# A change to a kernel

A Trainium2 kernel in raw Bass. Each change is traced through the code before it is run; then its result is given, and at the end why.

## The inputs

The reference program's inputs, by name, type and shape:

~~~text
L0_attn_inputs: float32 [4, 2048, 256]
L0_attn_rotation_params: float32 [16, 16]
L0_attn_entangle_params: float32 [16, 16]
L0_ffn_W_r: float32 [256, 256]
L0_ffn_W_k: float32 [256, 256]
L0_ffn_W_v: float32 [256, 256]
L0_ffn_mu_r: float32 [256]
L0_ffn_mu_k: float32 [256]
L1_attn_wq: float32 [256, 256]
L1_attn_wk: float32 [256, 256]
L1_attn_wv: float32 [256, 256]
L1_attn_w1: float32 [1024, 256]
L1_attn_b1: float32 [1024]
L1_attn_w2: float32 [256, 1024]
L1_attn_b2: float32 [256]
L1_attn_g1: float32 [256]
L1_attn_be1: float32 [256]
L1_attn_g2: float32 [256]
L1_attn_be2: float32 [256]
L1_ffn_w_gate: int32 [768, 256]
L1_ffn_w_up: int32 [768, 256]
L1_ffn_w_down: int32 [256, 768]
~~~

## The kernel

This version passes the check below. Parts that the changes do not touch are left out, as marked.

~~~python
import concourse.bass as bass
from concourse import mybir
from concourse.alu_op_type import AluOpType as ALU
from contextlib import ExitStack
F32, BF16, I32 = mybir.dt.float32, mybir.dt.bfloat16, mybir.dt.int32
ACT = mybir.ActivationFunctionType
AX = mybir.AxisListType
P = 128
B, T, C = 4, 2048, 256
EPS = 1e-5
H, D = 16, 16
NHD = B * H
BB = T // P
NB = B * BB
BANK = 512
QC = T // BANK
GH = P // D
GROUPS = NHD // GH
HALVES = 2 * BB
SLOTS = 3
AHEAD = 3
ROUNDS = QC
# ... lines 23 to 26 left out
ROWS_QK = BIAS + PARTS
SAFE = 75.0
PROBS = 4
N = 512
NC = B * T // N
CB = T // N
K4 = N // P
KC = C // P
F1, F2 = 1024, 768
M1, M2 = F1 // P, F2 // P
HG, DG = 4, 32
# ... lines 38 to 47 left out
class Chain:
    def __init__(self, eng, sem, base=0):
        self.eng, self.sem, self.base, self.n = eng, sem, base, 0
    def done(self, ins):
        ins.then_inc(self.sem, 1)
        self.n += 1
    def wait(self):
        self.eng.wait_ge(self.sem, self.base + self.n)
    def link(self, ins):
        self.done(ins)
        self.wait()
# ... lines 59 to 63 left out
def softmax_attention(nc, x_in, rot, ent, floats, ints, rows, weight_mem, row_mem, ident, heads_out):
    with ExitStack() as ctx:
        sb = lambda n, s, d=F32: ctx.enter_context(nc.sbuf_tensor(n, s, d))
        sem = lambda n: ctx.enter_context(nc.semaphore(n))
# ... lines 68 to 90 left out
        ps = ctx.enter_context(nc.psum_tensor("ps", [P, 8, BANK], F32))
        SCORES = [ps[:, 2 * s:2 * s + 2, :].rearrange("p a n -> p (a n)") for s in range(SLOTS)]
        ACC = ps[:, 6, :]
        TURN = ps[:, 7, :]
        TURNB = TURN.bitcast(BF16)
# ... lines 96 to 110 left out
        MAX_STEPS = 5
        SPLIT_STEPS = 4
# ... lines 113 to 115 left out
        def _(sp):
            for dst, src in ((rot_row, rot), (ent_row, ent)):
                sp.dma_start(dst[:, :], src.rearrange("h d -> (h d)").partition_broadcast(P)).then_inc(rot_loaded, 16)
            for dst, src in ((rot_col, rot), (ent_col, ent)):
                for half in range(KC):
                    sp.dma_start(dst[:, half:half + 1], src[half * GH:(half + 1) * GH, :].rearrange("h d -> (h d)").unsqueeze(1)).then_inc(rot_loaded, 16)
# ... lines 122 to 174 left out
        def _(pool):
# ... lines 176 to 182 left out
            def inverse_std(b):
                pool.wait_ge(var_ready, b + 1)
                pool.tensor_tensor(rstd[:, :], ve[:, :], neghalf[:, :], ALU.pow).then_inc(rstd_ready, 1)
# ... lines 186 to 196 left out
        def _(pe):
# ... lines 198 to 202 left out
            def turn_round(group, r):
                pe.wait_ge(round_staged, group * ROUNDS + r + 1)
                for k in range(QC):
                    last = nc.tensor.transpose(TURN[:, k * P:(k + 1) * P], staged[:, k, :], ident[:, :])
                last.then_inc(round_full, 1)
            def half_scores(i, slot, buf):
                j, half = i // 2, i % 2
                for n in range(2):
                    q0 = half * T // 2 + n * BANK
                    last = nc.tensor.matmul(SCORES[slot][:, n * BANK:(n + 1) * BANK], kT[buf][0:ROWS_QK, j * P:(j + 1) * P],
                                            qT[buf][0:ROWS_QK, q0:q0 + BANK], start=True, stop=True)
                last.then_inc(scores_ready, 1)
            def general_scores(head, group, e):
# ... lines 216 to 220 left out
                with pe.If(general > 0):
# ... lines 222 to 230 left out
                    for r in range(2):
                        pe.wait_ge(max_free, head * MAX_USES + BB * QC + r + 1)
                        for k in range(BB // 2):
                            last = nc.tensor.transpose(TURNB[:, k * P:(k + 1) * P], max_split[:, r * BB // 2 + k, :], identb[:, :])
                        last.then_inc(max_full, 1)
# ... lines 236 to 252 left out
            def group_of_heads(group, last_group):
                first = group * GH * HALVES
                for e in range(GH):
                    head, buf, last = group * GH + e, e % 2, last_group and e == GH - 1
                    nxt, nxt_group, nxt_e = head + 1, group + (e + 1) // GH, (e + 1) % GH
                    for j in range(BB):
# ... lines 259 to 275 left out
                        for half in range(2):
# ... lines 277 to 280 left out
                            pe.wait_ge(exps_done, first + last_use(at) + 1)
# ... lines 282 to 292 left out
        def _(act):
            with act.Fori(0, GROUPS) as group:
                for at in range(GH * HALVES):
                    j, half = at // 2, at % 2
# ... lines 297 to 299 left out
                    nc.scalar.activation(probs[:, j % PROBS, half * T // 2:(half + 1) * T // 2], SCORES[slot_of(at)], ACT.Exp).then_inc(exps_done, 1)
        @block.vector
        def _(dve):
# ... lines 303 to 318 left out
            def norm(b):
                ch = Chain(dve, norm_step, b * 2)
                x = lambda k: xs[:, b * BB + k, :]
                dve.wait_ge(x_loaded[b], 16)
                for k in range(BB):
                    ins = V.bn_stats(stats[:, k, :], x(k))
                ch.link(ins)
                for k in range(BB):
                    ins = V.bn_aggr(mv[:, k, :], stats[:, k, :])
                ch.link(ins)
                V.tensor_scalar(ve[:, :], mv[:, :, 1], EPS, None, ALU.add).then_inc(var_ready, 1)
                dve.wait_ge(rstd_ready, b + 1)
                for k in range(BB):
                    ins = V.tensor_scalar(x(k), x(k), mv[:, k, 0:1], rstd[:, k:k + 1], ALU.subtract, ALU.mult)
                ins.then_inc(normed, 1)
                dve.wait_ge(normed, b + 1)
            def split_round(group, r):
                ch = Chain(dve, split_step, (group * ROUNDS + r) * SPLIT_STEPS)
# ... lines 337 to 342 left out
                V.tensor_scalar(qk[:, 1, :], TURN, k_factor[:, bass.ds(group, 1)], None, ALU.mult).then_inc(round_read, 1)
# ... lines 344 to 347 left out
                ch.link(V.tensor_tensor(cut(2), qk[:, :, :], cut(1), ALU.subtract))
                dve.sem_inc(parts_ready, 1)
            def bounds(group):
                ch = Chain(dve, bound_step, group * 4)
                x = xs[:, bass.ds(group // KC * BB, BB), bass.ds(group % KC * P, P)].rearrange("p k (h d) -> p h k d", h=GH)
                w = weights_of_group(group)
                ch.link(V.tensor_tensor(weighted[:, :, :, :], x, x, ALU.mult))
                ch.link(V.tensor_tensor(weighted[:, :, :, :], weighted[:, :, :, :], w, ALU.mult))
                ch.link(V.tensor_reduce(bound[:, :, :], weighted[:, :, :, :], AX.X, ALU.add, apply_absolute_value=True))
                V.tensor_reduce(widest[:, 0, :], bound[:, :, :], AX.X, ALU.max).then_inc(bound_ready, 1)
                dve.wait_ge(widest_ready, group + 1)
                ch.link(V.tensor_scalar(flags[:, bass.ds(group * GH, GH)], widest[:, 1, :], SAFE, None, ALU.is_gt))
                dve.sem_inc(flags_ready, 1)
            def weights_of_group(group):
                half = group % KC
                w = rot_row[:, half * GH * D:(half + 1) * GH * D] if isinstance(half, int) else rot_row[:, bass.ds(half * GH * D, GH * D)]
                return w.rearrange("p (h d) -> p h d", h=GH).unsqueeze(2).broadcast_to([P, GH, BB, D])
            def prepare(head, group, e):
                buf = e % 2
                if not (isinstance(head, int) and head < 2):
# ... lines 368 to 371 left out
                with dve.If(general > 0):
# ... lines 373 to 377 left out
                    ch = Chain(dve, max_step, head * MAX_STEPS)
                    rest, rest2, cut = neg_max[:, :, 0], neg_max[:, :, 1], max_split[:, :, BIAS:BIAS + PARTS]
                    ch.link(V.tensor_reduce(rest, chunk_max[:, :, :], AX.X, ALU.max, negate=True))
                    ch.link(V.tensor_copy(cut[:, :, 0], rest))
                    ch.link(V.tensor_tensor(rest2, rest, cut[:, :, 0], ALU.subtract))
                    ch.link(V.tensor_copy(cut[:, :, 1], rest2))
                    ch.link(V.tensor_tensor(cut[:, :, 2], rest2, cut[:, :, 1], ALU.subtract))
# ... lines 385 to 398 left out
            def finish(head, group, e):
# ... lines 400 to 408 left out
                if not (isinstance(head, int) and head < 2):
                    dve.wait_ge(heads_stored[e % 2], (group * (GH // 2) + e // 2) * 16)
                V.tensor_tensor(dst, turned[:, :, :, 0:D], recip[:, :, :].unsqueeze(3).broadcast_to([P, QC, QC, D]), ALU.mult).then_inc(result_read, 1)
# ... lines 412 to 416 left out
            def group_of_heads(group, last_group):
                for e in range(GH):
# ... lines 419 to 421 left out
                    if isinstance(group, int) and group == 0 and ROUNDS < e < ROUNDS + B:
                        norm(e - ROUNDS)
                    if last_group and e == 1:
                        dve.wait_ge(weights_loaded, 48)
                        here = weight_mem[:, FLOAT_COLS:]
                        V.tensor_scalar(here, here.bitcast(I32), DEQUANT, None, ALU.mult).then_inc(weights_ready, 1)
                    if not (last_group and e == GH - 1):
                        prepare(head + 1, group + (e + 1) // GH, (e + 1) % GH)
                    if e == ROUNDS and not last_group:
                        bounds(group + 1)
                    finish(head, group, e)
            group_of_heads(0, False)
            with dve.Fori(1, GROUPS - 1) as group:
# ... lines 435 to 450 stand in the diff
                shift = SHIFT[STREAM[there]]
                if first < shift:
                    return 0
                if first >= shift + NC:
                    return NC
                return it - shift + (PLACE[there] < PLACE[here])
            return chunks_past
# ... lines 458 to 464 stand in the diff
            with eng.Fori(first, end) as it:
                once(it, first, end, streams)
def later_layers(nc, heads_in, x_in, W, ident, out):
    with ExitStack() as ctx:
        sb = lambda n, s, d=F32: ctx.enter_context(nc.sbuf_tensor(n, s, d))
        dram = lambda n: nc.dram_tensor(n, [NC, P, K4 * C], F32, kind="Internal").ap()
        sems = {}
        def sem(n):
            if n not in sems:
                sems[n] = ctx.enter_context(nc.semaphore(n))
            return sems[n]
        x2_dram, n2_dram, q_dram = dram("x2_dram"), dram("n2_dram"), dram("q_dram")
        tok = lambda n: sb(n, [P, K4, C])
# ... lines 478 to 488 stand in the diff
        kv_diag = sb("kv_diag", [P, KC, MSGW])
        q_in = chan("q_in")
        n2_in, x3, x3_b2, t2, x2_in, x4, x4_kept, y_out = (tok(n) for n in ("n2_in", "x3", "x3_b2", "t2", "x2_in", "x4", "x4_kept", "y_out"))
        o = f
        yT, n4T = chan("yT"), chan("n4T")
        denom = sb("denom", [P, K4, KC, HG])
        hT = sb("hT", [P, M1, N])
        gate = sb("gate", [P, 2, N])
        gated = sb("gated", [P, M2, N])
        norms = ("attn", "x1", "f", "x2", "x3", "o", "x4", "ffn")
        stats = {l: sb(f"stats_{l}", [P, K4, 6]) for l in norms}
        mv = {l: sb(f"mv_{l}", [P, K4, 2]) for l in norms}
        ve = {l: sb(f"ve_{l}", [P, K4]) for l in norms}
        rstd = {l: sb(f"rstd_{l}", [P, K4]) for l in norms}
        ve_n2, rstd_n2 = sb("ve_n2", [P, K4]), sb("rstd_n2", [P, K4])
        keep = sb("keep", [P, NC + 1])
        neghalf = sb("neghalf_k4", [P, K4])
        one_minus_mu = sb("one_minus_mu", [P, 2, KC])
        ps = ctx.enter_context(nc.psum_tensor("layers_ps", [P, 8, BANK], F32))
        banks = lambda a, n: ps[:, a:a + n, :]
        wide = lambda a, n: ps[:, a:a + n, :].rearrange("p a n -> p (a n)")
        blocks = lambda a: ps[:, a:a + 2, :].rearrange("p a (b n) -> p (a b) n", b=2)
# ... lines 511 to 514 left out
        def _(sp):
            heads_v = heads_in.rearrange("(b h) p (q n) -> b q p h n", b=B, q=CB)
            x_v = x_in.rearrange("b (q k p) c -> (b q) p k c", q=CB, p=P)
            out_v = out.rearrange("b (q k p) c -> (b q) p k c", q=CB, p=P)
            slab = lambda d, c: d[bass.ds(c, 1)].rearrange("a p n -> p (a n)")
            def load_in(c, past):
                sp.wait_ge(sem("attn_used"), c)
                sp.dma_start(attn[:, :, :, :].rearrange("p h k d -> p h (k d)"),
                             heads_v[bass.ds(c // CB, 1), bass.ds(c % CB, 1)].rearrange("a b p h n -> p (a b h) n")).then_inc(sem("attn_loaded"), 16)
                sp.wait_ge(sem("x1_done"), c)
                sp.dma_start(x0[:, :, :], x_v[bass.ds(c, 1)].rearrange("a p k c -> p (a k) c")).then_inc(sem("x0_loaded"), 16)
            def load_msg(c, past):
                sp.wait_ge(sem("msg_mm"), c * K4)
                sp.wait_ge(sem("q_stored"), c * 16 + 16)
                sp.dma_start(flat(q_in), slab(q_dram, c)).then_inc(sem("q_loaded"), 16)
                sp.wait_ge(sem("x3_done"), c)
                sp.wait_ge(sem("n2_stored"), c * 16 + 16)
                sp.dma_start(flat(n2_in), slab(n2_dram, c)).then_inc(sem("n2_loaded"), 16)
            def load_x2(c, past):
                sp.wait_ge(sem("x4_done"), c)
                sp.wait_ge(sem("x2_stored"), c * 16 + 16)
                sp.dma_start(flat(x2_in), slab(x2_dram, c)).then_inc(sem("x2_loaded"), 16)
            def store_x2_n2(c, past):
                sp.wait_ge(sem("x2_done"), c + 1)
                sp.dma_start(slab(x2_dram, c), flat(x2)).then_inc(sem("x2_stored"), 16)
                sp.wait_ge(sem("n2_done"), c + 1)
                sp.dma_start(slab(n2_dram, c), flat(n1)).then_inc(sem("n2_stored"), 16)
            def store_q(c, past):
                sp.wait_ge(sem("q_done"), c + 1)
                sp.dma_start(slab(q_dram, c), flat(q)).then_inc(sem("q_stored"), 16)
# ... lines 545 to 551 stand in the diff
        def _(pool):
            pool.memset(neghalf[:, :], -0.5).then_inc(sem("pool_ready"), 1)
            pool.wait_ge(sem("pool_ready"), 1)
            def inverse_std(l):
                def f(c, past):
                    pool.wait_ge(sem("ve_" + l), c + 1)
                    pool.tensor_tensor(rstd[l][:, :], ve[l][:, :], neghalf[:, :], ALU.pow).then_inc(sem("rstd_" + l), 1)
                return f
            def val(c, past):
                inverse_std("f")(c, past)
                inverse_std("x2")(c, past)
                pool.wait_ge(sem("ve_n2"), c + 1)
                pool.tensor_tensor(rstd_n2[:, :], ve_n2[:, :], neghalf[:, :], ALU.pow).then_inc(sem("rstd_n2"), 1)
            def msg(c, past):
# ... lines 566 to 575 stand in the diff
                for k in range(K4):
                    for h in range(KC):
                        last = nc.tensor.transpose(ps[:, h, k * P:(k + 1) * P], src[:, k, h * P:(h + 1) * P], ident[:, :])
                last.then_inc(sem(done), 1)
            def chan_out(dst, w, i, x, kk=KC):
                for k in range(kk):
                    last = nc.tensor.matmul(dst, w[:, k, i * P:(i + 1) * P], x[:, k, :], start=(k == 0), stop=(k == kk - 1))
                return last
            def tok_out(dst, x, blk, w, kk=KC):
# ... lines 585 to 629 stand in the diff
                                                start=(k == 0), stop=(k == K4 - 1))
                last.then_inc(sem("kv_mm"), 1)
# ... lines 632 to 679 stand in the diff
                    chan_out(ps[:, a, :], W["wg"], m, n4T).then_inc(sem("gate_mm"), 1)
                    chan_out(ps[:, a + 1, :], W["wu"], m, n4T).then_inc(sem("up_mm"), 1)
# ... lines 682 to 693 stand in the diff
            def mix(c, past):
                act.wait_ge(sem("mix_mm"), c + 1)
# ... lines 696 to 707 stand in the diff
                A(uT[:, :, :], banks(0, 2), ACT.Copy).then_inc(sem("uT_done"), 1)
            def qkv(c, past):
                act.wait_ge(sem("v2_mm"), c + 1)
# ... lines 711 to 719 stand in the diff
                A(yT[:, :, :], banks(0, 2), ACT.Copy).then_inc(sem("yT_done"), 1)
# ... lines 721 to 727 stand in the diff
                return f
            def turn_n4(c, past):
# ... lines 730 to 746 stand in the diff
            V = nc.vector
            setup = Chain(dve, sem("setup"))
            setup.done(V.memset(n1T[:, :, :], 0.0))
            setup.done(V.memset(kv_sums[:, :, :], 0.0))
            setup.done(V.memset(kv_diag[:, :, :], 0.0))
            setup.done(V.memset(keep[:, :], 1.0))
            setup.done(V.memset(v_ones[:, :, :, P:P + 1], 1.0))
            setup.done(V.memset(v_ones[:, :, :, P + 1:P + 2], 0.0))
            for i, mu in enumerate(("mu_r", "mu_k")):
                setup.done(V.tensor_scalar(one_minus_mu[:, i, :], W[mu][:, 0, :], -1.0, 1.0, ALU.mult, ALU.add))
            setup.wait()
            setup.link(V.memset(keep[:, 0:NC:CB], 0.0))
            V.memset(keep[:, NC:NC + 1], 0.0).then_inc(sem("carried"), 1)
            def norm_stats(l, src, c):
                ch = Chain(dve, sem("stats_" + l), c * 2)
                for k in range(K4):
                    ins = V.bn_stats(stats[l][:, k, :], src(k))
                ch.link(ins)
                dve.sem_inc(sem("waited"), 1)
                for k in range(K4):
                    ins = V.bn_aggr(mv[l][:, k, :], stats[l][:, k, :])
                ch.link(ins)
                V.tensor_scalar(ve[l][:, :], mv[l][:, :, 1], EPS, None, ALU.add).then_inc(sem("ve_" + l), 1)
            def norm_apply(l, dst, src, c):
                dve.wait_ge(sem("rstd_" + l), c + 1)
                for k in range(K4):
                    ins = V.tensor_scalar(dst(k), src(k), mv[l][:, k, 0:1], rstd[l][:, k:k + 1], ALU.subtract, ALU.mult)
                return ins
            blk = lambda t: (lambda k: t[:, k, :])
            attn_blk = lambda k: attn[:, :, k, :]
            def in0(c, past):
# ... lines 778 to 784 stand in the diff
                V.tensor_tensor(x1[:, :, :], x0[:, :, :], t1[:, :, :], ALU.add).then_inc(sem("x1_done"), 1)
                dve.wait_ge(sem("x1_done"), c + 1)
                norm_stats("x1", blk(x1), c)
            def in2(c, past):
                dve.wait_ge(sem("n2_stored"), c * 16)
                norm_apply("x1", blk(n1), blk(x1), c).then_inc(sem("n1_done"), 1)
            def mix(c, past):
# ... lines 792 to 798 stand in the diff
                        ch.done(V.tensor_scalar(dst[:, h, :], n1T[:, h, 0:N], one_minus_mu[:, i, h:h + 1], None, ALU.mult))
                ch.wait()
                for dst, mu, i in pairs:
                    for h in range(KC):
                        ins = V.scalar_tensor_tensor(dst[:, h, :], n1T[:, h, 1:N + 1], W[mu][:, 0, h:h + 1], dst[:, h, :], ALU.mult, ALU.add)
                ins.then_inc(sem("mixed"), 1)
                dve.wait_ge(sem("mixed"), c + 1)
# ... lines 806 to 813 stand in the diff
                dve.wait_ge(sem("r_read"), c + 1)
                V.tensor_tensor(flat(f), wide(2, 2), flat(r_gate), ALU.mult).then_inc(sem("f_done"), 1)
                dve.wait_ge(sem("f_done"), c + 1)
                norm_stats("f", blk(f), c)
                ch.link(norm_apply("f", blk(t1), blk(f), c))
                dve.wait_ge(sem("x2_stored"), c * 16)
                V.tensor_tensor(x2[:, :, :], x1[:, :, :], t1[:, :, :], ALU.add).then_inc(sem("x2_done"), 1)
                dve.wait_ge(sem("x2_done"), c + 1)
                norm_stats("x2", blk(x2), c)
                norm_apply("x2", blk(n1), blk(x2), c).then_inc(sem("n2_done"), 1)
                ch.link(V.tensor_tensor(ve_n2[:, :], rstd["x2"][:, :], rstd["x2"][:, :], ALU.mult))
                ch.link(V.tensor_tensor(ve_n2[:, :], ve_n2[:, :], mv["x2"][:, :, 1], ALU.mult))
# ... lines 826 to 852 stand in the diff
                    src = kv_sums[rows, bass.ds(c // CB, 1), :].rearrange("p a (g n) -> p (a g) n", g=KC)
# ... lines 854 to 860 stand in the diff
                    ch.link(V.reciprocal(denom[:, k:k + 2, :, :], denom[:, k:k + 2, :, :]))
                    for i in range(2):
                        ins = V.tensor_tensor(t2[:, k + i, :].rearrange("p (g h d) -> p g h d", g=KC, h=HG),
                                              both[:, i, :, 0:HG * DG].rearrange("p g (h d) -> p g h d", h=HG),
                                              denom[:, k + i, :, :].unsqueeze(3).broadcast_to([P, KC, HG, DG]), ALU.mult)
                ins.then_inc(sem("msg_read"), 1)
                dve.wait_ge(sem("msg_read"), c + 1)
                dve.wait_ge(sem("n2_loaded"), c * 16 + 16)
                dve.wait_ge(sem("x3_b2_done"), c)
                V.tensor_tensor(x3[:, :, :], n2_in[:, :, :], t2[:, :, :], ALU.add).then_inc(sem("x3_done"), 1)
                dve.wait_ge(sem("x3_done"), c + 1)
                norm_stats("x3", blk(x3), c)
            def y_in(c, past):
                ch = Chain(dve, sem("y_step"), c)
                dve.wait_ge(sem("rstd_x3"), c + 1)
                for k in range(K4):
                    ins = V.scalar_tensor_tensor(t2[:, k, :], x3[:, k, :], mv["x3"][:, k, 0:1], W["g2"], ALU.subtract, ALU.mult)
                ch.link(ins)
# ... lines 879 to 887 stand in the diff
                norm_stats("o", blk(o), c)
                dve.wait_ge(sem("yT_mm"), c + 1)
                ch.link(norm_apply("o", blk(t2), blk(o), c))
                dve.wait_ge(sem("x2_loaded"), c * 16 + 16)
                dve.wait_ge(sem("x4_kept"), c)
                V.tensor_tensor(x4[:, :, :], x2_in[:, :, :], t2[:, :, :], ALU.add).then_inc(sem("x4_done"), 1)
                dve.wait_ge(sem("x4_done"), c + 1)
                norm_stats("x4", blk(x4), c)
                norm_apply("x4", blk(t2), blk(x4), c).then_inc(sem("n4_done"), 1)
            def up(m):
                def f(c, past):
                    dve.wait_ge(sem("silu_done"), c * M2 + m + 1)
                    dve.wait_ge(sem("up_mm"), c * M2 + m + 1)
                    if m == 0:
                        dve.wait_ge(sem("down_mm"), c)
                    V.tensor_tensor(gated[:, m, :], ps[:, up_bank(m) + 1, :], gate[:, m % 2, :], ALU.mult).then_inc(sem("gated_done"), 1)
# ... lines 904 to 917 stand in the diff
        sb = lambda n, s: ctx.enter_context(nc.sbuf_tensor(n, s, F32))
        weight_mem = sb("weight_mem", [P, FLOAT_COLS + INT_COLS])
        row_mem = sb("row_mem", [P, len(ROWS), C])
        ident = sb("ident", [P, P])
        heads_dram = nc.dram_tensor("heads_dram", [NHD, P, BB * D], F32, kind="Internal").ap()
        W, at = {}, 0
        for name, k, n in FLOAT_WEIGHTS + INT_WEIGHTS:
            W[name] = weight_mem[:, at:at + k * n].rearrange("p (k n) -> p k n", k=k)
            at += k * n
        for i, name in enumerate(ROWS):
            W[name] = row_mem[:, i, :]
        softmax_attention(nc, x, rot, ent, floats, ints, rows, weight_mem, row_mem, ident, heads_dram)
        later_layers(nc, heads_dram, x, W, ident, out)
def kernel(**inputs):
# ... lines 932 to 937 left out
    a = {name: np.asarray(v) for name, v in inputs.items()}
# ... lines 939 to 949 left out
    arrays = {n: np.ascontiguousarray(v) for n, v in arrays.items()}
    nc = bacc.Bacc("TRN2", target_bir_lowering=False, num_devices=1)
    args = [nc.dram_tensor(n, v.shape, mybir.dt.from_np(v.dtype), kind="ExternalInput").ap() for n, v in arrays.items()]
    out = nc.dram_tensor("out_0_dram", (B, T, C), F32, kind="ExternalOutput").ap()
# ... lines 954 to 956 left out
~~~

## The check

Each version is built for the chip and then run in the instruction-level simulator with its race detector on. The run must end, and the outputs must be finite and agree with the reference within bounds. A version can fail by a data race, a semaphore race, a deadlock, NaN or inf, wrong values, a read of memory that it has not written, or a refusal by the build. The simulator fills memory that was never written with NaN and refuses most reads of bytes that still belong to an earlier tile.

## Change 1, to the kernel above

~~~diff
--- before.py
+++ after.py
@@ -435,16 +435,16 @@
                 group_of_heads(group, False)
             group_of_heads(GROUPS - 1, True)
             dve.wait_ge(weights_ready, 1)
-SHIFT = {"l": CB, "0": 0, "1": 1, "a": CB + 1, "b": CB + 2}
-ORDER = [("load_in", "0"), ("msg", "a"), ("load_msg", "l"), ("load_x2", "a"), ("up0", "b"), ("y", "a"), ("up1", "b"), ("up2", "b"), ("mix", "1"),
-         ("up3", "b"), ("yT", "a"), ("up4", "b"), ("up5", "b"), ("rk", "1"), ("fc0", "a"), ("val", "1"), ("fc1", "a"), ("proj0", "a"),
-         ("uT", "1"), ("proj1", "a"), ("qkv", "1"), ("in0", "0"), ("in1", "0"), ("down", "b"), ("in2", "0"), ("kv", "1"), ("nT", "a"), ("end", "b")]
+SHIFT = {"0": 0, "1": 1, "2": 2, "l": CB + 1, "a": CB + 2, "b": CB + 3}
+ORDER = [("msg", "a"), ("load_in", "0"), ("load_msg", "l"), ("load_x2", "a"), ("keep", "b"), ("up0", "b"), ("up1", "b"), ("y", "a"), ("up2", "b"), ("in1", "1"), ("in2", "1"),
+         ("yT", "a"), ("up3", "b"), ("up4", "b"), ("up5", "b"), ("mix", "1"), ("fc0", "a"), ("fc1", "a"), ("rk", "1"), ("down", "b"), ("val", "1"),
+         ("proj0", "a"), ("proj1", "a"), ("proj2", "a"), ("proj3", "a"), ("uT", "2"), ("qkv", "2"), ("end", "b"), ("kf", "2"), ("ql", "2"), ("kv", "2"), ("qf", "2"), ("nT", "a"), ("diag", "l"), ("in0", "0")]
+def loops():
+    cuts = sorted({shift + n for shift in SHIFT.values() for n in (0, 1, NC)})
+    return [(a, b, [s for s, shift in SHIFT.items() if shift <= a < shift + NC]) for a, b in zip(cuts, cuts[1:])]
 STREAM = dict(ORDER)
 PLACE = {stage: i for i, (stage, _) in enumerate(ORDER)}
-LOOPS = [(0, 1, "0"), (1, 2, "01"), (2, CB + 1, "01"), (CB + 1, CB + 2, "01a"), (CB + 2, CB + 3, "01ab"), (CB + 3, NC, "01ab"), (NC, NC + 1, "1ab"), (NC + 1, NC + CB + 1, "ab"), (NC + CB + 1, NC + CB + 2, "b")]
-SP_LOOPS = [(0, 1, "0"), (1, 2, "01"), (2, CB, "01"), (CB, CB + 1, "01l"), (CB + 1, CB + 2, "01la"), (CB + 2, CB + 3, "01lab"), (CB + 3, NC, "01lab"), (NC, NC + 1, "1lab"),
-            (NC + 1, NC + CB, "lab"), (NC + CB, NC + CB + 1, "ab"), (NC + CB + 1, NC + CB + 2, "b")]
-def run(eng, stages, loops=LOOPS):
+def run(eng, stages):
     def once(it, first, end, streams):
         def counter(here):
             def chunks_past(there):
@@ -458,7 +458,7 @@
         for stage, stream in ORDER:
             if stream in streams and stage in stages:
                 stages[stage](it - SHIFT[stream], counter(stage))
-    for first, end, streams in loops:
+    for first, end, streams in loops():
         if end - first == 1:
             once(first, first, end, streams)
         else:
@@ -478,11 +478,9 @@
         chan = lambda n: sb(n, [P, KC, N])
         flat = lambda t: t[:, :, :].rearrange("p a b -> p (a b)")
         attn = sb("attn", [P, H, K4, D])
-        x0, x1, t1, n1, f, x2, r_gate = (tok(n) for n in ("x0", "x1", "t1", "n1", "f", "x2", "r_gate"))
+        x0, x1, t1, n1, f, x2, r_gate, u = (tok(n) for n in ("x0", "x1", "t1", "n1", "f", "x2", "r_gate", "u"))
         n1T = sb("n1T", [P, KC, N + 1])
         xr, xk, k_act, uT, q = (chan(n) for n in ("xr", "xk", "k_act", "uT", "q"))
-        k_relu = chan("k_relu")
-        q_exp, k_exp = xr, r_gate
         k_feat = tok("k_feat")
         v_ones = sb("v_ones", [P, K4, KC, KVW])
         kv_sums = sb("kv_sums", [P, B, KC * KVW])
@@ -545,7 +543,7 @@
             def store_out(c, past):
                 sp.wait_ge(sem("y_done"), c + 1)
                 sp.dma_start(out_v[bass.ds(c, 1)].rearrange("a p k c -> p (a k) c"), y_out[:, :, :]).then_inc(sem("stored"), 16)
-            run(sp, {"load_in": load_in, "load_msg": load_msg, "load_x2": load_x2, "uT": store_x2_n2, "kv": store_q, "end": store_out}, SP_LOOPS)
+            run(sp, {"load_in": load_in, "load_msg": load_msg, "load_x2": load_x2, "val": store_x2_n2, "qf": store_q, "end": store_out})
             for name in ("stored", "x2_stored", "n2_stored", "q_stored"):
                 sp.wait_ge(sem(name), 16 * NC)
         @block.gpsimd
@@ -566,10 +564,10 @@
                 inverse_std("x3")(c, past)
                 pool.wait_ge(sem("o_done"), c)
                 pool.tensor_tensor(x3_b2[:, :, :], x3[:, :, :], W["b2"].unsqueeze(1).broadcast_to([P, K4, C]), ALU.add).then_inc(sem("x3_b2_done"), 1)
-            def proj1(c, past):
+            def proj(c, past):
                 inverse_std("o")(c, past)
                 inverse_std("x4")(c, past)
-            run(pool, {"in0": inverse_std("attn"), "in1": inverse_std("x1"), "val": val, "msg": msg, "proj1": proj1, "end": inverse_std("ffn")})
+            run(pool, {"in0": inverse_std("attn"), "in1": inverse_std("x1"), "val": val, "msg": msg, "proj3": proj, "end": inverse_std("ffn")})
         @block.tensor
         def _(pe):
             def turn(src, done):
@@ -585,45 +583,71 @@
                 for k in range(kk):
                     last = nc.tensor.matmul(dst, x[:, k, blk * P:(blk + 1) * P], w[:, k, :], start=(k == 0), stop=(k == kk - 1))
                 return last
+            def freed(name, n):
+                if not (isinstance(n, int) and n == 0):
+                    pe.wait_ge(sem(name), n)
+            def free_01(past):
+                freed("n1T_done", past("mix"))
+                freed("yT_done", past("yT"))
+                freed("uT_done", past("uT"))
+                freed("q_done", past("qkv"))
+                freed("n4T_done", past("nT"))
+            def free_23(past):
+                freed("k_read", past("rk"))
+                freed("f_done", past("val"))
+                freed("k_feat_done", past("qkv"))
+                freed("kv_done", past("kv"))
+                freed("msg_read", past("msg"))
+                freed("gated_done", past("up5") * M2)
+            def free_45(past):
+                freed("r_read", past("rk"))
+                freed("v_read", past("qkv"))
+                freed("gated_done", past("up5") * M2)
+            def free_67(past):
+                freed("msg_read", past("msg"))
+                freed("o_done", past("proj3"))
+                freed("ffn_read", past("down"))
             def mix(c, past):
                 pe.wait_ge(sem("n1_done"), c + 1)
-                pe.wait_ge(sem("q_done"), c)
-                pe.wait_ge(sem("n4T_done"), past("nT"))
+                free_01(past)
                 turn(n1, "mix_mm")
             def rk(c, past):
                 pe.wait_ge(sem("mixed"), c + 1)
-                pe.wait_ge(sem("kv_done"), c)
-                pe.wait_ge(sem("msg_read"), past("msg"))
-                pe.wait_ge(sem("gated_done"), past("up5") * M2)
+                free_45(past)
+                for k in range(K4):
+                    last = tok_out(blocks(4)[:, k, :], xr, k, W["wr"])
+                last.then_inc(sem("r_mm"), 1)
+                free_23(past)
                 for i in range(KC):
                     last = chan_out(ps[:, 2 + i, :], W["wk"], i, xk)
                 last.then_inc(sem("k_mm"), 1)
-                pe.wait_ge(sem("v_read"), c)
-                pe.wait_ge(sem("ffn_read"), past("end"))
-                for k in range(K4):
-                    last = tok_out(blocks(4)[:, k, :], xr, k, W["wr"])
-                last.then_inc(sem("r_mm"), 1)
             def val(c, past):
                 pe.wait_ge(sem("k_act_done"), c + 1)
+                free_23(past)
                 for k in range(K4):
                     last = tok_out(blocks(2)[:, k, :], k_act, k, W["wv"])
                 last.then_inc(sem("val_mm"), 1)
             def turn_u(c, past):
                 pe.wait_ge(sem("u_done"), c + 1)
-                pe.wait_ge(sem("yT_done"), past("yT"))
-                turn(t1, "uT_mm")
+                free_01(past)
+                turn(u, "uT_mm")
             def qkv(c, past):
                 pe.wait_ge(sem("uT_done"), c + 1)
-                for i, name in enumerate(("k2_mm", "v2_mm")):
-                    for k in range(K4):
-                        last = tok_out(blocks(2 + 2 * i)[:, k, :], uT, k, W["akv"][:, :, i * C:(i + 1) * C])
-                    last.then_inc(sem(name), 1)
+                free_23(past)
+                for k in range(K4):
+                    last = tok_out(blocks(2)[:, k, :], uT, k, W["akv"][:, :, 0:C])
+                last.then_inc(sem("k2_mm"), 1)
+                free_45(past)
+                for k in range(K4):
+                    last = tok_out(blocks(4)[:, k, :], uT, k, W["akv"][:, :, C:2 * C])
+                last.then_inc(sem("v2_mm"), 1)
+                free_01(past)
                 for i in range(KC):
                     last = chan_out(ps[:, i, :], W["aq"], i, uT)
                 last.then_inc(sem("q_mm"), 1)
             def kv(c, past):
-                pe.wait_ge(sem("k_feat_done"), c + 1)
                 pe.wait_ge(sem("v_read"), c + 1)
+                free_23(past)
                 for g in range(KC):
                     for k in range(K4):
                         last = nc.tensor.matmul(ps[:, 2, g * KVW:(g + 1) * KVW], k_feat[:, k, g * P:(g + 1) * P], v_ones[:, k, g, :],
@@ -632,48 +656,42 @@
             def msg(c, past):
                 pe.wait_ge(sem("q_loaded"), c * 16 + 16)
                 pe.wait_ge(sem("kv_diag_done"), c + 1)
-                pe.wait_ge(sem("kv_done"), past("kv"))
-                pe.wait_ge(sem("k_feat_done"), past("qkv"))
-                pe.wait_ge(sem("gated_done"), past("up5") * M2)
-                pe.wait_ge(sem("o_done"), c)
+                free_23(past)
+                free_67(past)
                 for k in range(K4):
                     for g in range(KC):
                         last = nc.tensor.matmul(ps[:, MSG_BANKS[k], g * MSGW:(g + 1) * MSGW], q_in[:, g, k * P:(k + 1) * P], kv_diag[:, g, :], start=True, stop=True)
                     last.then_inc(sem("msg_mm"), 1)
             def turn_y(c, past):
                 pe.wait_ge(sem("y_in_done"), c + 1)
-                pe.wait_ge(sem("n1T_done"), past("mix"))
-                pe.wait_ge(sem("n4T_done"), c)
+                free_01(past)
                 turn(t2, "yT_mm")
             def fc(half):
                 def f(c, past):
                     if half == 0:
                         pe.wait_ge(sem("yT_done"), c + 1)
-                        pe.wait_ge(sem("msg_read"), c + 1)
+                        free_67(past)
                     for i in range(half * M1 // 2, (half + 1) * M1 // 2):
                         if i >= 2:
                             pe.wait_ge(sem("gelu_done"), c * M1 + i - 1)
                         chan_out(ps[:, 6 + i % 2, :], W["w1"], i, yT).then_inc(sem("fc_mm"), 1)
                 return f
-            def proj(half):
+            def proj(k):
                 def f(c, past):
                     pe.wait_ge(sem("gelu_done"), c * M1 + M1)
-                    for k in (2 * half, 2 * half + 1):
-                        last = tok_out(blocks(6)[:, k, :], hT, k, W["w2"], M1)
-                    last.then_inc(sem("proj_mm"), 1)
+                    tok_out(blocks(6)[:, k, :], hT, k, W["w2"], M1).then_inc(sem("proj_mm"), 1)
                 return f
             def turn_n4(c, past):
                 pe.wait_ge(sem("n4_done"), c + 1)
-                pe.wait_ge(sem("q_done"), past("qkv"))
+                free_01(past)
                 turn(t2, "nT_mm")
             def up(m):
                 def f(c, past):
                     if m == 0:
                         pe.wait_ge(sem("n4T_done"), c + 1)
-                        pe.wait_ge(sem("ffn_read"), c)
-                        pe.wait_ge(sem("v_read"), past("qkv"))
+                        free_45(past)
                     elif m == 1:
-                        pe.wait_ge(sem("msg_read"), past("msg"))
+                        free_23(past)
                     else:
                         pe.wait_ge(sem("gated_done"), c * M2 + m - 1)
                     a = up_bank(m)
@@ -682,12 +700,12 @@
                 return f
             def down(c, past):
                 pe.wait_ge(sem("gated_done"), c * M2 + M2)
-                pe.wait_ge(sem("v_read"), past("qkv"))
-                for k in range(K4):
-                    last = tok_out(blocks(4)[:, k, :], gated, k, W["wd"], M2)
+                free_67(past)
+                for k in range(K4):
+                    last = tok_out(blocks(6)[:, k, :], gated, k, W["wd"], M2)
                 last.then_inc(sem("down_mm"), 1)
             run(pe, {"mix": mix, "rk": rk, "val": val, "uT": turn_u, "qkv": qkv, "kv": kv, "msg": msg, "yT": turn_y, "fc0": fc(0), "fc1": fc(1),
-                     "proj0": proj(0), "proj1": proj(1), "nT": turn_n4, "down": down, **{f"up{m}": up(m) for m in range(M2)}})
+                     **{f"proj{k}": proj(k) for k in range(K4)}, "nT": turn_n4, "down": down, **{f"up{m}": up(m) for m in range(M2)}})
         @block.scalar
         def _(act):
             A = nc.scalar.activation
@@ -696,12 +714,12 @@
                 act.wait_ge(sem("carried"), c + 1)
                 A(n1T[:, :, 1:N + 1], banks(0, 2), ACT.Copy).then_inc(sem("n1T_done"), 1)
             def rk(c, past):
+                act.wait_ge(sem("r_mm"), c + 1)
+                act.wait_ge(sem("f_done"), c)
+                A(flat(r_gate), wide(4, 2), ACT.Sigmoid).then_inc(sem("r_read"), 1)
                 act.wait_ge(sem("k_mm"), c + 1)
-                act.wait_ge(sem("k_act_done"), c)
-                A(k_relu[:, :, :], banks(2, 2), ACT.Relu).then_inc(sem("k_read"), 1)
-                act.wait_ge(sem("r_mm"), c + 1)
-                act.wait_ge(sem("k_feat_done"), c)
-                A(flat(r_gate), wide(4, 2), ACT.Sigmoid).then_inc(sem("r_read"), 1)
+                act.wait_ge(sem("val_mm"), c)
+                A(k_act[:, :, :], banks(2, 2), ACT.Relu).then_inc(sem("k_read"), 1)
             def turn_u(c, past):
                 act.wait_ge(sem("uT_mm"), c + 1)
                 act.wait_ge(sem("q_mm"), c)
@@ -711,9 +729,10 @@
                 act.wait_ge(sem("kv_mm"), c)
                 A(v_ones[:, :, :, 0:P], blocks(4).rearrange("p k (g n) -> p k g n", g=KC), ACT.Copy).then_inc(sem("v_read"), 1)
                 act.wait_ge(sem("k_low"), c + 1)
-                A(k_exp[:, :, :], k_exp[:, :, :], ACT.Exp).then_inc(sem("k_exp_done"), 1)
+                A(k_feat[:, :, :], k_feat[:, :, :], ACT.Exp).then_inc(sem("k_exp_done"), 1)
+            def q_exp(c, past):
                 act.wait_ge(sem("q_low"), c + 1)
-                A(q_exp[:, :, :], q_exp[:, :, :], ACT.Exp).then_inc(sem("q_exp_done"), 1)
+                A(q[:, :, :], q[:, :, :], ACT.Exp).then_inc(sem("q_exp_done"), 1)
             def turn_y(c, past):
                 act.wait_ge(sem("yT_mm"), c + 1)
                 act.wait_ge(sem("fc_mm"), c * M1)
@@ -721,7 +740,7 @@
             def fc(half):
                 def f(c, past):
                     if half == 0:
-                        act.wait_ge(sem("proj_mm"), c * 2)
+                        act.wait_ge(sem("proj_mm"), c * K4)
                     for i in range(half * M1 // 2, (half + 1) * M1 // 2):
                         act.wait_ge(sem("fc_mm"), c * M1 + i + 1)
                         A(hT[:, i, :], ps[:, 6 + i % 2, :], ACT.Gelu, bias=W["b1"][:, 0, i:i + 1]).then_inc(sem("gelu_done"), 1)
@@ -730,17 +749,17 @@
                 act.wait_ge(sem("nT_mm"), c + 1)
                 act.wait_ge(sem("up_mm"), c * M2)
                 A(n4T[:, :, :], banks(0, 2), ACT.Copy).then_inc(sem("n4T_done"), 1)
+            def keep_x4(c, past):
+                act.wait_ge(sem("x4_done"), c + 1)
+                act.wait_ge(sem("y_done"), c)
+                A(x4_kept[:, :, :], x4[:, :, :], ACT.Copy).then_inc(sem("x4_kept"), 1)
             def up(m):
                 def f(c, past):
-                    if m == 0:
-                        act.wait_ge(sem("x4_done"), c + 1)
-                        act.wait_ge(sem("y_done"), c)
-                        A(x4_kept[:, :, :], x4[:, :, :], ACT.Copy).then_inc(sem("x4_kept"), 1)
                     act.wait_ge(sem("gate_mm"), c * M2 + m + 1)
                     act.wait_ge(sem("gated_done"), c * M2 + max(m - 1, 0))
                     A(gate[:, m % 2, :], ps[:, up_bank(m), :], ACT.Silu).then_inc(sem("silu_done"), 1)
                 return f
-            run(act, {"mix": mix, "rk": rk, "uT": turn_u, "qkv": qkv, "yT": turn_y, "fc0": fc(0), "fc1": fc(1), "nT": turn_n4,
+            run(act, {"mix": mix, "rk": rk, "uT": turn_u, "qkv": qkv, "ql": q_exp, "keep": keep_x4, "yT": turn_y, "fc0": fc(0), "fc1": fc(1), "nT": turn_n4,
                       **{f"up{m}": up(m) for m in range(M2)}})
         @block.vector
         def _(dve):
@@ -778,7 +797,6 @@
                 dve.wait_ge(sem("attn_loaded"), c * 16 + 16)
                 norm_stats("attn", attn_blk, c)
             def in1(c, past):
-                dve.wait_ge(sem("uT_mm"), c)
                 norm_apply("attn", lambda k: t1[:, k, :].rearrange("p (h d) -> p h d", h=H), attn_blk, c).then_inc(sem("attn_used"), 1)
                 dve.wait_ge(sem("attn_used"), c + 1)
                 dve.wait_ge(sem("x0_loaded"), c * 16 + 16)
@@ -792,7 +810,6 @@
                 ch = Chain(dve, sem("mix_step"), c * 2 * KC)
                 dve.wait_ge(sem("n1T_done"), c + 1)
                 dve.wait_ge(sem("r_mm"), c)
-                dve.wait_ge(sem("q_done"), c)
                 pairs = ((xk, "mu_k", 1), (xr, "mu_r", 0))
                 for dst, mu, i in pairs:
                     for h in range(KC):
@@ -806,8 +823,7 @@
                 V.tensor_scalar(n1T[:, :, 0:1], n1T[:, :, N:N + 1], keep[:, bass.ds(c + 1, 1)], None, ALU.mult).then_inc(sem("carried"), 1)
             def rk(c, past):
                 dve.wait_ge(sem("k_read"), c + 1)
-                dve.wait_ge(sem("val_mm"), c)
-                V.tensor_tensor(k_act[:, :, :], k_relu[:, :, :], k_relu[:, :, :], ALU.mult).then_inc(sem("k_act_done"), 1)
+                V.tensor_tensor(k_act[:, :, :], k_act[:, :, :], k_act[:, :, :], ALU.mult).then_inc(sem("k_act_done"), 1)
             def val(c, past):
                 ch = Chain(dve, sem("val_step"), c * 4)
                 dve.wait_ge(sem("val_mm"), c + 1)
@@ -826,27 +842,31 @@
                 V.tensor_scalar(ve_n2[:, :], ve_n2[:, :], EPS, None, ALU.add).then_inc(sem("ve_n2"), 1)
                 dve.wait_ge(sem("n2_done"), c + 1)
                 dve.wait_ge(sem("rstd_n2"), c + 1)
-                for k in range(K4):
-                    ins = V.scalar_tensor_tensor(t1[:, k, :], n1[:, k, :], rstd_n2[:, k:k + 1], W["g1"], ALU.mult, ALU.mult)
+                dve.wait_ge(sem("uT_mm"), c)
+                for k in range(K4):
+                    ins = V.scalar_tensor_tensor(u[:, k, :], n1[:, k, :], rstd_n2[:, k:k + 1], W["g1"], ALU.mult, ALU.mult)
                 ch.link(ins)
-                V.tensor_tensor(t1[:, :, :], t1[:, :, :], W["be1"].unsqueeze(1).broadcast_to([P, K4, C]), ALU.add).then_inc(sem("u_done"), 1)
-            def qkv(c, past):
+                V.tensor_tensor(u[:, :, :], u[:, :, :], W["be1"].unsqueeze(1).broadcast_to([P, K4, C]), ALU.add).then_inc(sem("u_done"), 1)
+            def k_low(c, past):
                 dve.wait_ge(sem("k2_mm"), c + 1)
-                V.tensor_scalar(flat(k_exp), wide(2, 2), 0.0, None, ALU.min).then_inc(sem("k_low"), 1)
+                dve.wait_ge(sem("kv_mm"), c)
+                V.tensor_scalar(flat(k_feat), wide(2, 2), 0.0, None, ALU.min).then_inc(sem("k_low"), 1)
+            def k_features(c, past):
+                dve.wait_ge(sem("k_exp_done"), c + 1)
+                V.scalar_tensor_tensor(flat(k_feat), wide(2, 2), 0.0, flat(k_feat), ALU.max, ALU.add).then_inc(sem("k_feat_done"), 1)
+            def q_low(c, past):
                 dve.wait_ge(sem("q_mm"), c + 1)
-                V.tensor_scalar(flat(q_exp), wide(0, 2), 0.0, None, ALU.min).then_inc(sem("q_low"), 1)
-                dve.wait_ge(sem("k_exp_done"), c + 1)
-                V.scalar_tensor_tensor(flat(k_feat), wide(2, 2), 0.0, flat(k_exp), ALU.max, ALU.add).then_inc(sem("k_feat_done"), 1)
+                dve.wait_ge(sem("q_stored"), c * 16)
+                V.tensor_scalar(flat(q), wide(0, 2), 0.0, None, ALU.min).then_inc(sem("q_low"), 1)
+            def q_features(c, past):
                 dve.wait_ge(sem("q_exp_done"), c + 1)
-                dve.wait_ge(sem("q_stored"), c * 16)
-                V.scalar_tensor_tensor(flat(q), wide(0, 2), 0.0, flat(q_exp), ALU.max, ALU.add).then_inc(sem("q_done"), 1)
+                V.scalar_tensor_tensor(flat(q), wide(0, 2), 0.0, flat(q), ALU.max, ALU.add).then_inc(sem("q_done"), 1)
             def kv(c, past):
                 dve.wait_ge(sem("kv_mm"), c + 1)
                 slot = kv_sums[:, bass.ds(c // CB, 1), :].rearrange("p a n -> p (a n)")
                 V.scalar_tensor_tensor(slot, slot, keep[:, bass.ds(c, 1)], ps[:, 2, 0:KC * KVW], ALU.mult, ALU.add).then_inc(sem("kv_done"), 1)
                 dve.wait_ge(sem("kv_done"), c + 1)
-            def msg(c, past):
-                ch = Chain(dve, sem("msg_step"), c * K4)
+            def diag(c, past):
                 dve.wait_ge(sem("msg_mm"), c * K4)
                 for h in range(HG):
                     rows = slice(h * DG, (h + 1) * DG)
@@ -854,7 +874,10 @@
                     V.tensor_copy(kv_diag[rows, :, h * DG:(h + 1) * DG], src[:, :, h * DG:(h + 1) * DG])
                     ins = V.tensor_copy(kv_diag[rows, :, HG * DG + h:HG * DG + h + 1], src[:, :, P:P + 1])
                 ins.then_inc(sem("kv_diag_done"), 1)
+            def msg(c, past):
+                ch = Chain(dve, sem("msg_step"), c * K4)
                 dve.wait_ge(sem("msg_mm"), c * K4 + K4)
+                dve.wait_ge(sem("nT_mm"), c)
                 for k in range(0, K4, 2):
                     both = ps[:, MSG_BANKS[k]:MSG_BANKS[k] + 2, 0:KC * MSGW].rearrange("p k (g n) -> p k g n", g=KC)
                     ch.link(V.tensor_scalar(denom[:, k:k + 2, :, :], both[:, :, :, HG * DG:MSGW], EPS_ATTN, None, ALU.add))
@@ -879,9 +902,9 @@
                 for k in range(K4):
                     ins = V.scalar_tensor_tensor(t2[:, k, :], t2[:, k, :], rstd["x3"][:, k:k + 1], W["be2"], ALU.mult, ALU.add)
                 ins.then_inc(sem("y_in_done"), 1)
-            def proj1(c, past):
+            def proj(c, past):
                 ch = Chain(dve, sem("proj_step"), c)
-                dve.wait_ge(sem("proj_mm"), c * 2 + 2)
+                dve.wait_ge(sem("proj_mm"), c * K4 + K4)
                 dve.wait_ge(sem("x3_b2_done"), c + 1)
                 V.tensor_tensor(flat(o), wide(6, 2), flat(x3_b2), ALU.add).then_inc(sem("o_done"), 1)
                 dve.wait_ge(sem("o_done"), c + 1)
@@ -904,14 +927,14 @@
                 return f
             def end(c, past):
                 dve.wait_ge(sem("down_mm"), c + 1)
-                ffn_blk = lambda k: blocks(4)[:, k, :]
+                ffn_blk = lambda k: blocks(6)[:, k, :]
                 norm_stats("ffn", ffn_blk, c)
                 dve.wait_ge(sem("stored"), c * 16)
                 norm_apply("ffn", blk(y_out), ffn_blk, c).then_inc(sem("ffn_read"), 1)
                 dve.wait_ge(sem("ffn_read"), c + 1)
                 dve.wait_ge(sem("x4_kept"), c + 1)
                 V.tensor_tensor(y_out[:, :, :], y_out[:, :, :], x4_kept[:, :, :], ALU.add).then_inc(sem("y_done"), 1)
-            run(dve, {"in0": in0, "in1": in1, "in2": in2, "mix": mix, "rk": rk, "val": val, "qkv": qkv, "kv": kv, "msg": msg, "y": y_in, "proj1": proj1,
+            run(dve, {"in0": in0, "in1": in1, "in2": in2, "mix": mix, "rk": rk, "val": val, "qkv": k_low, "kf": k_features, "ql": q_low, "qf": q_features, "kv": kv, "diag": diag, "msg": msg, "y": y_in, "proj3": proj,
                       "end": end, **{f"up{m}": up(m) for m in range(M2)}})
 def transformer(nc, x, rot, ent, floats, ints, rows, out):
     with ExitStack() as ctx:
~~~

### Trace

1. The hunks, in order.
   - `SHIFT`, `ORDER`, `loops()`: new stream "2", shifts 0, 1, 2, 5, 6, 7. Stages are reordered and one loop list serves all engines.
   - Tiles: `u` is added; `k_relu`, `q_exp` and `k_exp` go.
   - SP: `store_x2_n2` at "val", `store_q` at "qf".
   - Pool: `proj1` becomes `proj3`.
   - PE: `free_01`, `free_23`, `free_45` and `free_67` replace single waits. `rk` does r before k, `proj` splits into four, and `down` moves from banks 4-5 to 6-7.
   - ACT: Relu goes into `k_act`, the exps run in place on `k_feat` and `q`, and `keep_x4` is its own stage.
   - DVE: qkv splits into `k_low`, `k_features`, `q_low`, `q_features`; `diag` leaves msg; u replaces t1; `end` reads `blocks(6)`.

2. Loops. NC = 16 and CB = 4, so the cuts are 0, 1, 2, 3, 5, 6, 7, 8, 16, 17, 18, 21, 22, 23. Every stream's shift and shift + NC are among the cuts, so `first < shift` and `first >= shift + NC` classify each range correctly. At it = 7 the chunks are: "0" 7, "1" 6, "2" 5, "l" 2, "a" 1, "b" 0. At it = 22 only "b" runs, with chunk 15.

3. Space. One tile `u` of 1024 floats per partition replaces `k_relu`, also 1024. The sum does not grow.

4. Does u deadlock? DVE val at it waits `dve.wait_ge(sem("uT_mm"), c)` with c = it-1, so it needs `turn_u` of chunk it-2, which PE runs later in the same iteration. PE reaches uT through down, val and proj0-3. Those need `gated_done`, `k_act_done` and `gelu_done`, none of which follows the DVE wait. `u_done` for chunk it-2 came in the previous iteration. The `f_done` that qkv wants comes earlier inside val than the wait. It closes.

5. Is `xk` overwritten too early, now that `r_mm` precedes `k_mm`? DVE mix(c) waits `n1T_done` at c+1 and `r_mm` at c, and has no wait on `k_mm`. But DVE rk(c-1) earlier waited `k_read` at c, and ACT raises that after `act.wait_ge(sem("k_mm"), c + 1)`. Closed by `k_read`.

6. k and q features. `k_low` waits `kv_mm` at c before writing `k_feat`. ACT exponentiates after `k_low`, and kf waits `k_exp_done`. PE kv gets `k_feat_done` at `past("qkv")` = c+1 through `free_23`. `q_low` waits `q_stored` at c*16, and qf waits `q_exp_done`. nT, the next user of banks 0-1, waits `q_done` at it-1, which is chunk it-2, finished at qf. Each in-place operand has a writer and a wait.

7. diag. Chunk c runs at it = c+5, after kv of chunk c+3. For c = 0 that is chunk 3, the end of batch 0. `msg_mm` at c*K4 guards the old `kv_diag`. PE msg waits `kv_diag_done` at c+1, raised one iteration earlier. Correct.

8. t2. msg overwrites it after `dve.wait_ge(sem("nT_mm"), c)`, and proj waits `yT_mm`. Within msg and y, waits on `msg_read`, `x3_done` and the chain order the rest. The aliases `o = f` finish inside val and proj3 respectively.

9. Stores and loads. SP's load_in(it) needs `attn_used` from in1 of chunk it-1, which DVE runs before in0(it). `x2_stored`, `n2_stored`, `q_stored` and `stored` each gate the next production, so no two DMAs of one counter are in flight.

10. Banks 6-7 have users msg, fc, proj and now down. PE order in one iteration: msg, fc0, fc1, rk, down, val, proj0-3. fc writes `ps[:, 6 + i % 2, :]`, and with M1 = 8 the last two tiles are i = 6 in bank 6 and i = 7 in bank 7. fc(7) waits `gelu_done` at `c * M1 + i - 1` = c*8+6, covering gelus 0 to 5. Gelus 6 and 7 are still open.

11. What does down wait for before writing those banks? It has `gated_done` at c*M2+M2, and `free_67`: `msg_read` at `past("msg")`, `o_done` at `past("proj3")`, `ffn_read` at `past("down")`. None is `gelu_done`. At it = 7: `gated_done` 6, `msg_read` 2, `o_done` 1, `ffn_read` 0. Gelus 6 and 7 of chunk 1 need the count 16, which PE never asks for here.

12. Could rk, between fc1 and down, order it indirectly? `mixed` at 7 comes from DVE mix after ACT's `n1T_done`, a stage before fc on ACT. `free_45` wants `r_read` at 6, the previous rk; `free_23` wants `k_read` 6, `f_done` 6, `kv_done` 5 and `msg_read` 2. `gated_done` 6 follows the silus of up5, also before fc on ACT. No path passes through ACT's gelus 6 and 7. PE's matmuls of down into banks 6 and 7 and ACT's reads of the same banks and partitions are therefore unordered. The rk matmuls in between give time, not order. The Trainium skill's PSUM page says a TensorE write and a ScalarE read of one bank and quadrant at once is a collision that the hardware does not arbitrate.

13. What follows down? `proj(k)` waits only `gelu_done` at c*M1+M1, then writes `blocks(6)`. It does not wait for `ffn_read`. DVE runs proj3 before end, and proj3 waits `proj_mm` at c*K4+K4. So when `end` does `norm_stats("ffn", blocks(6)...)`, the down result of chunk it-7 has already been replaced by the proj result of chunk it-6. This holds on every schedule for it = 7 to 21, so chunks 0 to 14 are wrong. Only chunk 15 at it = 22, with stream "a" ended, survives. This overwrite is ordered by `proj_mm`, so by itself it shows as wrong values.

14. Remaining places. `keep_x4` waits `y_done` at c and `x4_done`, and proj3 waits `x4_kept` at c. up0 and up1 use `free_45` and `free_23` with the previous v, q, kv and msg reads. The body of `up_bank` is left out, but the waits cover banks 2 to 5.

15. Weighing. Two faults come from moving down to banks 6-7. The first met is at it = 7: down's write against gelus 6 and 7, with no wait between them, reported during the run by a detector that follows order. The second, the ffn result lost under proj, is seen only when outputs are compared, and would be the outcome if the detector saw only real overlap. No wait cycle or unwritten read was found. The forecast is a data race on PSUM banks 6-7, with wrong values as the alternative.

Verdict before the run: it fails with a data race (chance of passing: 3 in 100).

### Result

The version failed with a data race.

~~~text
PsumBankConflict: PSUM bank conflict (core 0): PE WRITE(layers_ps) and the earlier Activation READ(layers_ps) both use PSUM bank 6, partitions 0-31, and nothing orders them: the earlier instruction is Activation instruction #2112 and engine PE is only synchronized with Activation instructions through #2111.
Prior Instruction I-13257 : ACT Activation wait:S[fc_mm]>=15 out=[dt.float32@hT_set+3072:[[4096, 128], [1, 512]]] in=[dt.float32@layers_ps_set+3072:[[4096, 128], [1, 512]], dt.float32@weight_mem_set+7178:[[11788, 128], [1, 1]], 1, 0] func=ActivationFunctionType.Gelu  update:S[gelu_done]++1
Current Instruction I-11611 :  PE Matmult wait:S[o_done]>=1 out=[dt.float32@layers_ps_set+3072:[[4096, 128], [1, 256]]] in=[dt.float32@weight_mem_set+10252:[[11788, 128], [1, 256]], dt.float32@gated_set:[[3072, 128], [1, 128]]] start_tensor_calc=True stop_tensor_calc=False tile_size=(128, 128) tile_position=(0, 0) 
~~~

## Trying a fix

Steps 11 and 13 found it: the Matmult under `o_done`>=1 is `down`, and Activation #2112, under `fc_mm`>=15, is the bank-6 gelu i = 6. Placing `down` after `qkv` cures both; it cannot stand before `uT`, since PE's `uT` must precede `proj3`'s `o_done`.

~~~diff
--- before.py
+++ after.py
@@ -438,6 +438,6 @@
 SHIFT = {"0": 0, "1": 1, "2": 2, "l": CB + 1, "a": CB + 2, "b": CB + 3}
 ORDER = [("msg", "a"), ("load_in", "0"), ("load_msg", "l"), ("load_x2", "a"), ("keep", "b"), ("up0", "b"), ("up1", "b"), ("y", "a"), ("up2", "b"), ("in1", "1"), ("in2", "1"),
-         ("yT", "a"), ("up3", "b"), ("up4", "b"), ("up5", "b"), ("mix", "1"), ("fc0", "a"), ("fc1", "a"), ("rk", "1"), ("down", "b"), ("val", "1"),
-         ("proj0", "a"), ("proj1", "a"), ("proj2", "a"), ("proj3", "a"), ("uT", "2"), ("qkv", "2"), ("end", "b"), ("kf", "2"), ("ql", "2"), ("kv", "2"), ("qf", "2"), ("nT", "a"), ("diag", "l"), ("in0", "0")]
+         ("yT", "a"), ("up3", "b"), ("up4", "b"), ("up5", "b"), ("mix", "1"), ("fc0", "a"), ("fc1", "a"), ("rk", "1"), ("val", "1"),
+         ("proj0", "a"), ("proj1", "a"), ("proj2", "a"), ("proj3", "a"), ("uT", "2"), ("qkv", "2"), ("down", "b"), ("end", "b"), ("kf", "2"), ("ql", "2"), ("kv", "2"), ("qf", "2"), ("nT", "a"), ("diag", "l"), ("in0", "0")]
 def loops():
     cuts = sorted({shift + n for shift in SHIFT.values() for n in (0, 1, NC)})
~~~

`proj` waits for all eight gelus, and `past("proj3")` in `down` now counts this iteration's `o_done`, 2 at it = 7. The next `msg` waits for `ffn_read`, so `end` reads its own result. The new risk is a wait cycle, but PE passes `uT` and `qkv` before it needs `o_done`, and DVE raises that before `end`. No tile grows. A hidden fault elsewhere in the large change remains possible; a pass is likely. Chance of passing: 87 in 100.

The patched version passed the check.

The run confirms that the new place of `down` satisfies the check and closes no wait cycle; the patched version was not run on a chip. It cures both faults and keeps banks 6-7, but gives up the early place of `down` between rk and val: its matmuls now wait for this iteration's `o_done`. The overwrite was never reported by a run.

## Why change 1 failed

The rule, from the Trainium skill's PSUM page and the message: a TensorE write and a ScalarE read of one bank and quadrant need an order. Before the change `down` used `blocks(4)`, away from the gelu banks, and rk waited for `ffn_read` at `past("end")` before its r matmuls wrote `blocks(4)` again.

A chip is exposed too: the wait is absent, though the rk matmuls make an actual overlap less likely (not run).

The trace in hindsight. Steps 10 to 12 decided the race, and step 13 the overwrite that a repair also had to end. The message names only bank 6; the same pair in bank 7 is likely. One detail of step 14 is false: it names q among the reads that `free_45` and `free_23` wait for, but neither helper waits on q; `q_done` is in `free_01`, and what `free_23` waits for is `k_feat_done`. The verdict did not rest on it. The result settles step 15's doubt whether the detector goes by order or by real overlap: it says "nothing orders them". Step 13's overwrite was not reached by the failing run, but follows from the printed code, and the patched version lacks it. Step 4's chain, in which DVE's val waits for PE's `uT`, also bounded the repair: `down`, once it needs this iteration's `o_done`, cannot stand before `uT`. Step 14 leaned on the left-out body of `up_bank`, without effect on the finding.

To carry over. When a stage's output moves to other PSUM banks, list every reader and writer of the new banks in queue order, and check that some wait, the stage's own, an earlier one of its engine or a chain through other engines, orders the stage after the last reader on another engine, and that the next writer is ordered in the same way after the read of the moved result.
